# A change to a kernel

A Trainium2 kernel in Tile. Each change is traced through the code before it is run; then its result is given, and at the end why.

## The inputs

From the reference program:

~~~python
kernel_name = 'mk_adj_preln_d2_adj_512_c6f238'
~~~

The reference program's inputs, by name, type and shape:

~~~text
x: float32 [64, 256, 512]
adj: bool [64, 256, 256]
L0_gnn_map_w: float32 [512, 512]
L0_gnn_map_b: float32 [512]
L0_gnn_q_w: float32 [512, 512]
L0_gnn_q_b: float32 [512]
L0_gnn_k_w: float32 [512, 512]
L0_gnn_k_b: float32 [512]
L0_gnn_gcn_map_w: float32 [512, 512]
L0_gnn_gcn_map_b: float32 [512]
L0_gnn_gcn_W: float32 [64, 64]
L1_gnn_Wq: float32 [512, 256]
L1_gnn_Wk: float32 [512, 256]
L1_gnn_Wv: float32 [512, 256]
L1_gnn_Wo: float32 [256, 512]
L1_gnn_bo: float32 [512]
~~~

## The kernel

This version passes the check below. Parts that the changes do not touch are left out, as marked.

~~~python
from contextlib import ExitStack
import concourse.bass as bass
import concourse.tile as tile
from concourse import mybir
from concourse.masks import make_identity
from concourse._compat import with_exitstack
F32 = mybir.dt.float32
BF16 = mybir.dt.bfloat16
I32 = mybir.dt.int32
U8 = mybir.dt.uint8
AF = mybir.ActivationFunctionType
ALU = mybir.AluOpType
AX = mybir.AxisListType
BIG = 2.0 ** 100
LN_EPS = 1e-5
COS_EPS = 1e-8
THRESHOLD = 0.1
SUM_MAX = 2.0 ** 60
class Weights:
    def __init__(self, nc, const, a):
        P, D, DH = 128, a["x"].shape[2], 64
        self.nc, self.const, self.a = nc, const, a
        self.ident = const.tile([P, P], F32, name="ident")
        make_identity(nc, self.ident)
        self.wm, self.bm = self.load_w("map_wT", "wm"), self.load_b("map_b", "bm")
        self.gt = const.tile([P, P], F32, name="gt")
        nc.vector.memset(self.gt, 0.0)
        for j in range(2):
            nc.scalar.dma_start(out=self.gt[j * DH:(j + 1) * DH, j * DH:(j + 1) * DH], in_=a["gcn_WT"])
        self.gb = const.tile([P, D // P], F32, name="gb")
        nc.scalar.dma_start(out=self.gb, in_=a["gcn_map_b"].rearrange("(c p) -> p c", p=P))
        self.ident_b = const.tile([P, P], BF16, name="ident_b")
        nc.vector.tensor_copy(self.ident_b, self.ident)
        self.ones = const.tile([P, DH], F32, name="ones")
        nc.vector.memset(self.ones, 1.0)
        self.blk32 = const.tile([P, 32], F32, name="blk32")
        nc.vector.memset(self.blk32, 0.0)
        self.sel = const.tile([P, 2, P], F32, name="sel")
        for j in range(2):
            nc.vector.memset(self.blk32[j * DH:(j + 1) * DH, j * 16:(j + 1) * 16], 1.0)
            for k in range(2):
                r = 32 * k + 16 * j
                nc.vector.tensor_add(self.sel[:, k, j * DH:(j + 1) * DH], self.ident[:, r:r + 1].to_broadcast([P, DH]),
                                     self.ident[:, r + DH:r + DH + 1].to_broadcast([P, DH]))
        self.wc = const.tile([P, D // P, D], F32, name="wc")
        self.bc = const.tile([P, D], F32, name="bc")
    def load_w(self, key, name):
        ap = self.a[key]
        t = self.const.tile([128, ap.shape[0] // 128, ap.shape[1]], F32, name=name)
        self.nc.gpsimd.dma_start(out=t, in_=ap.rearrange("(c p) f -> p c f", p=128))
        return t
    def load_seven(self, key, name):
        ap = self.a[key]
        half = ap.shape[0] // 2
        t = self.const.tile([128, 7, half // 128, half], F32, name=name)
        for n, (i, j) in enumerate(((0, 0), (1, 0), (1, 1), (0, 1))):
            block = ap[i * half:(i + 1) * half, j * half:(j + 1) * half]
            self.nc.gpsimd.dma_start(out=t[:, n], in_=block.rearrange("(c p) f -> p c f", p=128))
        return t
    def finish_seven(self, t):
        sub = self.nc.vector.tensor_sub
        sub(t[:, 5], t[:, 2], t[:, 3])
        sub(t[:, 3], t[:, 3], t[:, 0])
        sub(t[:, 4], t[:, 2], t[:, 3])
        sub(t[:, 6], t[:, 1], t[:, 4])
    def load_b(self, key, name):
        ap = self.a[key]
        t = self.const.tile([128, ap.shape[0] // 128], F32, name=name)
        self.nc.scalar.dma_start(out=t, in_=ap.rearrange("(c p) -> p c", p=128))
        return t
    def load_rest(self):
        self.wq, self.bq = self.load_seven("q_wT", "wq"), self.load_b("q_b", "bq")
        self.wk, self.bk = self.load_seven("k_wT", "wk"), self.load_b("k_b", "bk")
        self.wv1 = self.load_w("Wv", "wv1")
        self.wq1, self.wk1 = self.load_w("Wq", "wq1"), self.load_w("Wk", "wk1")
        self.wo1 = self.load_w("Wo", "wo1")
        bo = self.a["bo"]
        self.bo_b = self.const.tile([128, bo.shape[0]], F32, name="bo_b")
        self.nc.gpsimd.dma_start(out=self.bo_b, in_=bass.AP(tensor=bo.tensor, offset=bo.offset,
                                                            ap=[[0, 128], [1, bo.shape[0]]]))
    def load_folded(self, gws):
        gw = self.a["gcn_map_w"].rearrange("(c p) f -> p c f", p=128)
        for k, t in enumerate(gws):
            self.nc.gpsimd.dma_start(out=t, in_=gw[:, 2 * k:2 * k + 2, :])
    def fold(self, gws, gbb, bank):
        nc, P = self.nc, 128
        NKC = self.wc.shape[1]
        nc.vector.tensor_copy(gbb, self.gb[:, :, None].to_broadcast([P, NKC, P]))
        p = bank("p_bc", [P, NKC * P])
        for k in range(NKC):
            nc.tensor.matmul(p[:, k * P:(k + 1) * P], gbb[:, k, :], self.gt, start=True, stop=True)
        nc.vector.tensor_copy(self.bc, p)
        for c in range(NKC):
            p = bank(f"p_wc{c}", [P, NKC * P])
            for k in range(NKC):
                nc.tensor.matmul(p[:, k * P:(k + 1) * P], gws[k // 2][:, k % 2, c * P:(c + 1) * P], self.gt,
                                 start=True, stop=True)
            nc.vector.tensor_copy(self.wc[:, c, :], p)
@with_exitstack
def fast_path(ctx, tc, a, w, chk, out):
    nc = tc.nc
    x, adj = a["x"], a["adj"]
    B, S, D = x.shape
    P, DH = 128, 64
    H0, NKC = D // DH, D // P
    INNER = a["Wq"].shape[1]
    NIC = INNER // P
    NT = S // P
    SCALE = DH ** -0.5
    io = ctx.enter_context(tc.tile_pool(name="io", bufs=4))
    sb2 = ctx.enter_context(tc.tile_pool(name="sb2", bufs=2))
    sb1 = ctx.enter_context(tc.tile_pool(name="sb1", bufs=1))
    small = ctx.enter_context(tc.tile_pool(name="small", bufs=4))
    ring = ctx.enter_context(tc.tile_pool(name="ring", bufs=8, space=bass.MemoryType.PSUM))
# ... lines 115 to 117 left out
    def bank(name, shape=(P, 2, S), dtype=F32):
        return ring.tile(list(shape), dtype, tag="bank", name=name)
    class Graph:
        pass
    def load(i):
        g = Graph()
        g.i, g.last, g.e, g.d = i, i == B - 1, {}, {}
        g.xs = io.tile([P, NT, D], F32, tag="xs", name=f"xs{i}")
        nc.sync.dma_start(out=g.xs, in_=x_t[i])
        g.ad = io.tile([P, NT, S], U8, tag="ad", name=f"ad{i}", bufs=3)
        nc.sync.dma_start(out=g.ad, in_=adj_t[i])
        return g
    def moments(g, tag):
        st = small.tile([P, NT, 6], F32, tag="st", name=f"st{tag}")
        g.mv = small.tile([P, NT, 2], F32, tag="mv", name=f"mv{tag}")
        for t in range(NT):
            nc.vector.bn_stats(st[:, t, :], g.xs[:, t, :])
            nc.vector.bn_aggr(g.mv[:, t, :], st[:, t, :])
        g.rs = small.tile([P, NT], F32, tag="rs", name=f"rs{tag}")
        nc.vector.tensor_scalar_add(g.rs, g.mv[:, :, 1], LN_EPS)
    def deviations(g):
        nc.scalar.activation(g.rs, g.rs, AF.Sqrt)
        nc.vector.reciprocal(g.rs, g.rs)
    def normalized(g, tag):
        g.xn = []
        for t in range(NT):
            xn = sb2.tile([P, D], F32, tag="xn", name=f"xn{tag}_{t}")
            nc.vector.tensor_scalar(xn, g.xs[:, t, :], g.mv[:, t, 0:1], g.rs[:, t:t + 1],
                                    op0=ALU.subtract, op1=ALU.mult)
            g.xn.append(xn)
    def turned(g, tag):
        hT = sb2.tile([P, NKC, S], F32, tag="hT", name=f"hT{tag}")
        for t, xn in enumerate(g.xn):
            p = bank(f"p_t{tag}_{t}", [P, NKC, P])
            for c in range(NKC):
                nc.tensor.transpose(p[:, c, :], xn[:, c * P:(c + 1) * P], w.ident)
            nc.scalar.activation(hT[:, :, t * P:(t + 1) * P], p, AF.Relu)
        return hT
    def features_first(wt, src, ms, name):
        p = bank(name)
        nk = wt.shape[1]
        for n, m in enumerate(ms):
            for c in range(nk):
                nc.tensor.matmul(p[:, n, :], wt[:, c, m * P:(m + 1) * P], src[:, c, :],
                                 start=(c == 0), stop=(c == nk - 1))
        return p
    HC = NKC // 2
    def left_factors(src, name):
        a = [src[:, HC * k:HC * (k + 1), t * P:(t + 1) * P] for t in range(2) for k in range(2)]
        ss = sb1.tile([P, 4, HC, P], F32, tag="ss", name=f"ss{name}")
        nc.gpsimd.tensor_add(ss[:, 0], a[2], a[3])
        nc.gpsimd.tensor_sub(ss[:, 1], ss[:, 0], a[0])
        nc.gpsimd.tensor_sub(ss[:, 2], a[0], a[2])
        nc.gpsimd.tensor_sub(ss[:, 3], a[1], ss[:, 1])
        return a + [ss[:, k] for k in range(4)]
    def seven_products(left, wt, bias, dst, name):
        a11, a12, a21, a22, s1, s2, s3, s4 = left
        opened = set()
        def product(p, region, block, src):
            for f in range(HC):
                for c in range(HC):
                    nc.tensor.matmul(region[:, f, :], wt[:, block, c, f * P:(f + 1) * P], src[:, c, :],
                                     start=p not in opened, stop=True, skip_group_check=True)
                    opened.add(p)
        def biased(region, features, what):
            t = sb2.tile([P, HC, P], F32, tag=f"u{what}", name=f"u{what}{name}")
            for f in range(HC):
                m = HC * features + f
                nc.scalar.activation(t[:, f, :], region[:, f, :], AF.Identity, bias=bias[:, m:m + 1])
            return t
        def out(tokens, features, x, y):
            nc.vector.tensor_add(dst[:, HC * features:HC * (features + 1), tokens * P:(tokens + 1) * P], x, y)
        p24 = bank(f"{name}_24", [P, 2, HC, P])
        product("24", p24[:, 0], 1, a12)
        product("24", p24[:, 1], 6, a22)
        p2 = biased(p24[:, 0], 0, 2)
        p4 = biased(p24[:, 1], 0, 4)
        yield
        pz = bank(f"{name}_z", [P, HC, P])
        product("z", pz, 0, a11)
        out(0, 0, pz, p2)
        p53 = bank(f"{name}_53", [P, 2, HC, P])
        product("53", p53[:, 0], 3, s1)
        product("53", p53[:, 1], 2, s4)
        p5 = biased(p53[:, 0], 1, 5)
        yield
        product("z", pz, 4, s2)
        u4 = sb2.tile([P, HC, P], F32, tag="uu", name=f"uu{name}")
        nc.vector.tensor_add(u4, pz, p5)
        out(0, 1, p53[:, 1], u4)
        yield
        product("z", pz, 5, s3)
        out(1, 1, pz, p5)
        out(1, 0, pz, p4)
    def edges(g):
        g.adb = sb1.tile([P, NT, S], BF16, tag="adb", name=f"adb{g.i}")
        nc.gpsimd.tensor_copy(g.adb, g.ad)
        g.keep = small.tile([P, NT], F32, tag="keep", name=f"keep{g.i}")
        nc.gpsimd.tensor_scalar(g.keep, g.ad[:, :, 0], -1.0, 1.0, op0=ALU.mult, op1=ALU.add)
    def masks(g):
        pa = bank(f"p_a{g.i}", [P, NT, S], BF16)
        for j in range(NT):
            for t in range(NT):
                nc.tensor.transpose(pa[:, j, t * P:(t + 1) * P], g.adb[:, t, j * P:(j + 1) * P], w.ident_b)
        g.mask0 = sb2.tile([P, NT * S], BF16, tag="mask0", name=f"mask0_{g.i}")
        g.mask1 = sb2.tile([P, NT * S], BF16, tag="mask1", name=f"mask1_{g.i}", bufs=3)
        paf = pa.rearrange("p j q -> p (j q)")
        nc.scalar.copy(g.mask1, paf)
        nc.scalar.activation(g.mask0, paf, AF.Copy, scale=-1.0, bias=1.0)
    def mapped(g):
        g.mT = sb1.tile([P, NKC, S], F32, tag="mT", name=f"mT{g.i}")
        g.sq = []
        for n in range(NKC // 2):
            p = features_first(w.wm, g.hT, (2 * n, 2 * n + 1), f"p_m{g.i}_{n}")
            for m in (2 * n, 2 * n + 1):
                nc.vector.tensor_scalar_add(g.mT[:, m, :], p[:, m - 2 * n, :], w.bm[:, m:m + 1])
            sq = sb2.tile([P, 2, S], F32, tag="sq", name=f"sq{g.i}_{n}")
            nc.scalar.activation(sq, g.mT[:, 2 * n:2 * n + 2, :], AF.Square)
            g.sq.append(sq)
        g.left = left_factors(g.mT, f"q{g.i}")
    def messages(g, t):
        if t == 0:
            g.sem = sb2.tile([P, NT, D], F32, tag="sem", name=f"sem{g.i}")
        p = bank(f"p_s{g.i}_{t}", [P, D])
        for c in range(NKC):
            nc.tensor.matmul(p, g.hT[:, c, t * P:(t + 1) * P], w.wc[:, c, :], start=(c == 0), stop=(c == NKC - 1))
        nc.vector.tensor_add(g.sem[:, t, :], p, w.bc)
    def norms(g):
        p = bank(f"p_n{g.i}", [P, S])
        for c in range(NKC):
            nc.tensor.matmul(p[32 * c:32 * (c + 1), :], w.blk32, g.sq[c // 2][:, c % 2, :], start=True, stop=True)
        return p
    def lengths(g, p):
        g.rn = sb1.tile([P, S], F32, tag="rn", name=f"rn{g.i}")
        nc.vector.tensor_scalar_max(g.rn, p, COS_EPS * COS_EPS)
    def spread(g):
        ps = [bank(f"p_b{g.i}_{h}") for h in range(2)]
        for k in range(2):
            for h in range(2):
                r = slice(h * DH, (h + 1) * DH)
                nc.tensor.matmul(ps[h][:, k, :], w.sel[r, k, :], g.rn[r, :], start=True, stop=True)
        g.nT = sb1.tile([P, NKC, S], F32, tag="nT", name=f"nT{g.i}")
        for h in range(2):
            c = slice(2 * h, 2 * h + 2)
            nc.vector.tensor_mul(g.nT[:, c, :], g.mT[:, c, :], ps[h])
    def queries(g):
        g.qT = sb1.tile([P, NKC, S], F32, tag="qT", name=f"qT{g.i}")
        return seven_products(g.left, w.wq, w.bq, g.qT, f"p_q{g.i}")
    def keys(g):
        g.kT = sb1.tile([P, NKC, S], F32, tag="kT", name=f"kT{g.i}")
        return seven_products(g.left, w.wk, w.bk, g.kT, f"p_k{g.i}")
    def products(rows, cols, c, name):
        ps = [bank(f"{name}_{s}", [P, NT, S]) for s in range(2)]
        for j in range(NT):
            for s in range(2):
                h = slice(s * DH, (s + 1) * DH)
                nc.tensor.matmul(ps[s][:, j, :], rows[h, c, j * P:(j + 1) * P], cols[h, c, :], start=True, stop=True)
        return ps
    def exps(ps, mask, name):
        e = sb2.tile([P, 2, NT * S], F32, tag="e", name=f"e{name}", bufs=6)
        for s, p in enumerate(ps):
            nc.scalar.activation(e[:, s, :], p.rearrange("p j q -> p (j q)"), AF.Exp, scale=SCALE)
        nc.vector.tensor_mul(e, e, mask[:, None, :].to_broadcast([P, 2, NT * S]))
        return e
    def far(ps, e):
        for s, p in enumerate(ps):
            nc.vector.scalar_tensor_tensor(e[:, s, :], p.rearrange("p j q -> p (j q)"), THRESHOLD, e[:, s, :],
                                           op0=ALU.is_gt, op1=ALU.mult)
    def halves(e, name):
        d = sb2.tile([P, 2, S], F32, tag="d", name=f"d{name}", bufs=6)
        nc.gpsimd.tensor_add(d, e[:, :, :S], e[:, :, S:])
        return d
    def weighed(av, n, vs, q, h0):
        for j in range(NT):
            for s in range(2):
                nc.tensor.matmul(av[s * DH:(s + 1) * DH, n, :], vs[:, j, (h0 + s) * DH:(h0 + s + 1) * DH],
                                 q[:, s, j * S:(j + 1) * S], start=(j == 0), stop=(j == NT - 1))
    def far_off(g, c, co):
        far(co, g.e[c])
        if not g.last:
            for j in range(NT):
                nc.gpsimd.tensor_add(g.d[c], g.d[c], g.e[c][:, :, j * S:(j + 1) * S])
    def values(g, n):
        av = bank(f"av{g.i}_{n}")
        for c in (2 * n, 2 * n + 1):
            weighed(av, c - 2 * n, g.sem, g.e[c], 2 * c)
        nc.scalar.activation(g.avs[:, 2 * n:2 * n + 2, :], av, AF.Relu)
    def sums(g):
        sm = bank(f"sm{g.i}")
        for n in range(2):
            for k in range(4):
                c, s = 2 * n + k // 2, k % 2
                parts = [g.d[c][:, s, :]]
                if g.last:
                    parts += [g.e[c][:, s, j * S:(j + 1) * S] for j in range(NT)]
                for m, part in enumerate(parts):
                    nc.tensor.matmul(sm[32 * k:32 * (k + 1), n, :], w.ones[:, :32], part,
                                     start=(m == 0), stop=(m == len(parts) - 1))
        nc.scalar.activation(g.sms, sm, AF.Copy, accum_out=chk[:, g.i, 0:1])
    def sums_back(g):
        rt = bank(f"rt{g.i}", [P, NT, 2, P])
        for t in range(NT):
            for n in range(2):
                nc.tensor.transpose(rt[:, t, n, :], g.sms[:, n, t * P:(t + 1) * P], w.ident)
        r = small.tile([P, NT * H0], F32, tag="r", name=f"r{g.i}")
        nc.vector.reciprocal(r, rt.rearrange("p t n (k r) -> p (t n k) r", r=32)[:, :, 0])
        rc = small.tile([P, NT * H0], F32, tag="rc", name=f"rc{g.i}")
        nc.scalar.activation(rc, r, AF.Copy, accum_out=chk[:, g.i, 1:2])
        g.rk = small.tile([P, NT, H0], F32, tag="rk", name=f"rk{g.i}")
        for t in range(NT):
            nc.vector.tensor_scalar_mul(g.rk[:, t, :], r[:, t * H0:(t + 1) * H0], g.keep[:, t:t + 1])
    def heads_back(g):
        for t in range(NT):
            p = bank(f"p_l{g.i}_{t}", [P, NKC, P])
            for c in range(NKC):
                nc.tensor.transpose(p[:, c, :], g.avs[:, c, t * P:(t + 1) * P], w.ident)
            o = sb2.tile([P, H0, DH], F32, tag="o", name=f"o{g.i}_{t}")
            nc.vector.tensor_mul(o, p.rearrange("p c (h d) -> p (c h) d", d=DH),
                                 g.rk[:, t, :, None].to_broadcast([P, H0, DH]))
            nc.gpsimd.tensor_add(g.xs[:, t, :], g.xs[:, t, :], o.rearrange("p h d -> p (h d)"))
    def values1(b):
        av = bank(f"av1_{b.i}")
        for c in range(NIC):
            weighed(av, c, b.v, b.e1[c], 2 * c)
        b.avs1 = sb1.tile([P, NIC, S], F32, tag="avs1", name=f"avs1_{b.i}")
        nc.scalar.copy(b.avs1, av)
    def sums1(b):
        zb = bank(f"zb{b.i}")
        for c in range(NIC):
            for s in range(2):
                parts = [b.e1[c][:, s, j * S:(j + 1) * S] for j in range(NT)] if b.last else [b.d1[c][:, s, :]]
                for m, part in enumerate(parts):
                    nc.tensor.matmul(zb[s * DH:(s + 1) * DH, c, :], w.ones, part,
                                     start=(m == 0), stop=(m == len(parts) - 1))
        b.z = sb1.tile([P, NIC, S], F32, tag="z", name=f"z{b.i}")
        nc.scalar.activation(b.z, zb, AF.Copy, accum_out=chk[:, b.i, 2:3])
    def divided(b):
        rz = b.rz = sb1.tile([P, NIC, S], F32, tag="rz", name=f"rz{b.i}")
        nc.vector.reciprocal(rz, b.z)
        b.oT = sb1.tile([P, NIC, S], F32, tag="oT", name=f"oT{b.i}")
        nc.vector.tensor_mul(b.oT, b.avs1, rz)
    def result(b, t):
        p = bank(f"p_o{b.i}_{t}", [P, D])
        for c in range(NIC):
            nc.tensor.matmul(p, b.oT[:, c, t * P:(t + 1) * P], w.wo1[:, c, :], start=(c == 0), stop=(c == NIC - 1))
        nc.vector.tensor_add(b.xs[:, t, :], p, b.xs[:, t, :])
    def period(i):
        g = graphs.get(i) if i < B else None
        b, nx, n2 = graphs.get(i - 1), graphs.get(i + 1), graphs.get(i + 2)
        if g:
            spread(g)
            for c in range(NKC):
                g.e[c] = exps(products(g.kT, g.qT, c, f"sc0_{i}_{c}"), g.mask0, f"0_{i}_{c}")
                g.d[c] = halves(g.e[c], f"0_{i}_{c}")
        if nx:
            mapped(nx)
        co, sc = {}, {}
# ... lines 375 to 381 left out
        if b:
            b.e1 = [exps(sc[k], b.mask1, f"1_{b.i}_{k}") for k in range(NIC)]
# ... lines 384 to 388 left out
        if nx:
            messages(nx, 0)
            q = queries(nx)
            for _ in range(3):
                next(q)
            messages(nx, 1)
            next(q, None)
# ... lines 396 to 402 left out
        if g:
            g.avs = sb1.tile([P, NKC, S], F32, tag="wide", name=f"avs{i}")
            g.sms = sb1.tile([P, 2, S], F32, tag="sms", name=f"sms{i}")
# ... lines 406 to 412 left out
        if b:
            nc.scalar.activation(b.z, b.rz, AF.Copy, accum_out=chk[:, b.i, 3:4])
# ... lines 415 to 432 left out
        if b:
# ... lines 434 to 442 left out
        if nx:
            next(k, None)
# ... lines 445 to 447 left out
        if g:
            g.v = sb1.tile([P, NT, INNER], F32, tag="v", name=f"v{i}")
# ... lines 450 to 455 left out
            g.q1T = sb1.tile([P, NIC, S], F32, tag="q1T", name=f"q1T{i}")
            g.k1T = sb1.tile([P, NIC, S], F32, tag="k1T", name=f"k1T{i}")
            nc.scalar.copy(g.q1T, features_first(w.wq1, hT, range(NIC), f"p_q1{i}"))
            nc.scalar.copy(g.k1T, features_first(w.wk1, hT, range(NIC), f"p_k1{i}"))
        if n2:
            masks(n2)
            n2.hT = turned(n2, f"0_{n2.i}")
    with tc.manual_schedule():
        graphs = {0: load(0)}
        gws = [sb2.tile([P, 2, D], F32, tag="e", name=f"gw{k}", bufs=6) for k in range(2)]
# ... lines 466 to 468 left out
        def first(n):
            edges(graphs[n])
            moments(graphs[n], f"0_{n}")
            deviations(graphs[n])
            normalized(graphs[n], f"0_{n}")
            masks(graphs[n])
            graphs[n].hT = turned(graphs[n], f"0_{n}")
        first(0)
        g = graphs[0]
        mapped(g)
        w.fold(gws, sb2.tile([P, NKC, P], F32, tag="o", name="gbb"), bank)
        for t in (w.wq, w.wk):
            w.finish_seven(t)
# ... lines 482 to 485 left out
        messages(g, 0)
        messages(g, 1)
        q, k = queries(g), keys(g)
        for step in (q, k) * 4:
            next(step, None)
# ... lines 491 to 495 left out
def general_path(ctx, tc, a, w, out):
    nc = tc.nc
    x, adj = a["x"], a["adj"]
    B, S, D = x.shape
    P, DH = 128, 64
    H0, NKC = D // DH, D // P
    INNER = a["Wq"].shape[1]
    H1, NIC = INNER // DH, INNER // P
    NT = S // P
    SCALE = DH ** -0.5
    one = ctx.enter_context(tc.tile_pool(name="gone", bufs=1))
    wq = one.tile([P, NKC, D], F32, tag="gwq", name="gwq")
    nc.sync.dma_start(out=wq, in_=a["q_wT"].rearrange("(c p) f -> p c f", p=P))
    wk = one.tile([P, NKC, D], F32, tag="gwk", name="gwk")
    nc.sync.dma_start(out=wk, in_=a["k_wT"].rearrange("(c p) f -> p c f", p=P))
    two = ctx.enter_context(tc.tile_pool(name="gtwo", bufs=2))
    small = ctx.enter_context(tc.tile_pool(name="gsmall", bufs=4))
    ps2 = ctx.enter_context(tc.tile_pool(name="gps2", bufs=2, space=bass.MemoryType.PSUM))
    ps1 = ctx.enter_context(tc.tile_pool(name="gps1", bufs=4, space=bass.MemoryType.PSUM))
    blk = one.tile([P, P], F32, tag="gblk", name="gblk")
# ... lines 516 to 521 left out
    def bank(name, shape):
        return ps1.tile(shape, F32, tag="gbank", name=name)
    def norm_relu_T(xs, tag):
        hT = one.tile([P, NKC, S], F32, tag="ghT", name=f"ghT{tag}")
        for t in range(NT):
            st = small.tile([P, 6], F32, tag="gst", name=f"gst{tag}_{t}")
            mv = small.tile([P, 2], F32, tag="gmv", name=f"gmv{tag}_{t}")
            rs = small.tile([P, 1], F32, tag="grs", name=f"grs{tag}_{t}")
# ... lines 530 to 534 left out
            xn = two.tile([P, D], F32, tag="gxn", name=f"gxn{tag}_{t}")
# ... lines 536 to 540 left out
        return hT
    def features_first(wt, src, m, name):
        p = bank(name, [P, S])
        nk = wt.shape[1]
        for c in range(nk):
            nc.tensor.matmul(p, wt[:, c, m * P:(m + 1) * P], src[:, c, :], start=(c == 0), stop=(c == nk - 1))
        return p
    def tokens_first(wt, src, t, name):
        nk, width = wt.shape[1], wt.shape[2]
        p = bank(name, [P, width])
        for c in range(nk):
            nc.tensor.matmul(p, src[:, c, t * P:(t + 1) * P], wt[:, c, :], start=(c == 0), stop=(c == nk - 1))
        return p
    def exp_scores(neg, qT, kT, t, c0, name, sums=None):
        sc = ps2.tile([P, 2, 2, S], F32, tag="gsc", name=f"gsc{name}")
# ... lines 556 to 562 left out
        mx = small.tile([P, 2, 2], F32, tag="gmx", name=f"gmx{name}")
        nc.vector.tensor_reduce(mx, sc, AX.X, ALU.max)
        nc.vector.tensor_scalar_mul(mx, mx, -SCALE)
        e = two.tile([P, 2, 2, S], F32, tag="ge", name=f"ge{name}")
# ... lines 567 to 572 left out
    def mix(e, v, h0, name):
        eT = two.tile([P, 2, 2, NT, P], F32, tag="geT", name=f"geT{name}")
# ... lines 575 to 588 left out
    with tc.For_i(0, B) as b:
        xs = one.tile([P, NT, D], F32, tag="gxs", name="gxs")
        nc.sync.dma_start(out=xs, in_=x_t[:, bass.ds(b * NT, NT), :])
        ad = one.tile([P, NT, S], U8, tag="gad", name="gad")
        nc.sync.dma_start(out=ad, in_=adj_t[:, bass.ds(b * NT, NT), :])
        neg0 = one.tile([P, NT, S], BF16, tag="gneg0", name="gneg0")
        nc.gpsimd.tensor_scalar(neg0, ad, -BIG, 0.0, op0=ALU.mult, op1=ALU.add)
        neg1 = one.tile([P, NT, S], BF16, tag="gneg1", name="gneg1")
        nc.gpsimd.tensor_scalar(neg1, ad, -1.0, BIG, op0=ALU.add, op1=ALU.mult)
        keep = one.tile([P, NT], F32, tag="gkeep", name="gkeep")
        nc.gpsimd.tensor_scalar(keep, ad[:, :, 0], -1.0, 1.0, op0=ALU.mult, op1=ALU.add)
        hT = norm_relu_T(xs, "0")
        mT = one.tile([P, NKC, S], F32, tag="gmT", name="gmT")
        nT = one.tile([P, NKC, S], F32, tag="gnT", name="gnT")
        for m in range(NKC):
            p = features_first(w.wm, hT, m, f"gp_m{m}")
            nc.vector.tensor_scalar_add(mT[:, m, :], p, w.bm[:, m:m + 1])
        sem = one.tile([P, NT, H0, DH + 1], F32, tag="gsem", name="gsem")
        nc.gpsimd.memset(sem[:, :, :, DH:], 1.0)
        for t in range(NT):
            p = tokens_first(w.wc, hT, t, f"gp_s{t}")
            nc.vector.tensor_add(sem[:, t, :, :DH], p.rearrange("p (h d) -> p h d", d=DH),
                                 w.bc.rearrange("p (h d) -> p h d", d=DH))
        for m in range(NKC):
            sq = two.tile([P, S], F32, tag="gsq", name=f"gsq{m}")
# ... lines 614 to 616 left out
            rn = two.tile([P, S], F32, tag="grn", name=f"grn{m}")
# ... lines 618 to 621 left out
        qT = one.tile([P, NKC, S], F32, tag="gqT", name="gqT")
        kT = one.tile([P, NKC, S], F32, tag="gkT", name="gkT")
# ... lines 624 to 628 left out
        for t in range(NT):
            for g in range(H0 // 4):
                name = f"0_{t}_{g}"
                zs = small.tile([P, 4], F32, tag="gzs", name=f"gzs{name}")
                e = exp_scores(neg0, qT, kT, t, 2 * g, name, sums=zs)
                co = ps2.tile([P, 2, 2, S], F32, tag="gsc", name=f"gco{name}")
# ... lines 635 to 641 left out
                r = small.tile([P, 4], F32, tag="gr", name=f"gr{name}")
# ... lines 643 to 645 left out
                o = two.tile([P, 4, DH], F32, tag="go", name=f"go{name}")
# ... lines 647 to 650 left out
        hT = norm_relu_T(xs, "1")
        for t in range(NT):
            nc.gpsimd.tensor_add(xs[:, t, :], xs[:, t, :], w.bo_b)
        q1T = one.tile([P, NIC, S], F32, tag="gq1T", name="gq1T")
        k1T = one.tile([P, NIC, S], F32, tag="gk1T", name="gk1T")
# ... lines 656 to 658 left out
        v = one.tile([P, NT, H1, DH + 1], F32, tag="gv", name="gv")
# ... lines 660 to 663 left out
        for t in range(NT):
# ... lines 665 to 667 left out
            r = small.tile([P, 4], F32, tag="gr", name=f"gr{name}")
            nc.vector.reciprocal(r, av[:, :, DH])
            o = two.tile([P, 4, DH], F32, tag="go", name=f"go{name}")
# ... lines 671 to 675 left out
            oT = two.tile([P, NIC, P], F32, tag="goT", name=f"goT{name}")
# ... lines 677 to 680 left out
            y = two.tile([P, D], F32, tag="gy", name=f"gy{name}")
# ... lines 682 to 704 left out
):
# ... lines 706 to 708 left out
    P = 128
    const = ctx.enter_context(tc.tile_pool(name="const", bufs=1))
    w = Weights(nc, const, a)
    B = x.shape[0]
    chk = const.tile([P, B, 4], F32, name="chk")
    nc.vector.memset(chk, 0.0)
    fast_path(tc, a, w, chk, out)
    bad = const.tile([1, 1], I32, name="bad")
    with tc.tile_pool(name="fps", bufs=1, space=bass.MemoryType.PSUM) as psum:
        nc.vector.tensor_single_scalar(chk, chk, SUM_MAX, op=ALU.is_le)
        ok = const.tile([P, 1], F32, name="ok")
        nc.vector.tensor_reduce(ok, chk, AX.XY, ALU.min)
        p = psum.tile([1, P], F32, name="p_ok")
        nc.tensor.transpose(p, ok, w.ident)
        low = const.tile([1, 1], F32, name="low")
# ... lines 724 to 727 left out
_INS = ["x", "adj", "L0_gnn_map_w", "L0_gnn_map_b", "L0_gnn_q_w", "L0_gnn_q_b", "L0_gnn_k_w", "L0_gnn_k_b",
        "L0_gnn_gcn_map_w", "L0_gnn_gcn_map_b", "L0_gnn_gcn_W", "L1_gnn_Wq", "L1_gnn_Wk", "L1_gnn_Wv",
        "L1_gnn_Wo", "L1_gnn_bo"]
_TRANSPOSED = {"L0_gnn_map_w", "L0_gnn_q_w", "L0_gnn_k_w", "L0_gnn_gcn_W"}
def kernel(**inputs):
# ... lines 733 to 739 left out
    for name in _INS:
# ... lines 741 to 743 left out
        args.append(nc.dram_tensor(f"in_{name}_dram", a.shape, _mybir.dt.from_np(a.dtype), kind="ExternalInput").ap())
    o = nc.dram_tensor("out_0_dram", inputs["x"].shape, _mybir.dt.float32, kind="ExternalOutput").ap()
# ... lines 746 to 750 left out
~~~

## The check

Each version is built for the chip and then run in the instruction-level simulator with its race detector on. The run must end, and the outputs must be finite and agree with the reference within bounds. A version can fail by a data race, a semaphore race, a deadlock, NaN or inf, wrong values, a read of memory that it has not written, or a refusal by the build. The simulator fills memory that was never written with NaN and refuses most reads of bytes that still belong to an earlier tile. Tile gives a tile its slot at its first write; tiles of one tag take their slots in the order in which the code first writes them, while other ready work may be reordered; a deadlock over slots is found when the kernel is built.

## Change 1, to the kernel above

~~~diff
--- before.py
+++ after.py
@@ -17,12 +17,13 @@
 THRESHOLD = 0.1
 SUM_MAX = 2.0 ** 60
 class Weights:
+    BLOCKS = ((0, 0), (1, 0), (1, 1), (0, 1))
     def __init__(self, nc, const, a):
         P, D, DH = 128, a["x"].shape[2], 64
         self.nc, self.const, self.a = nc, const, a
         self.ident = const.tile([P, P], F32, name="ident")
         make_identity(nc, self.ident)
-        self.wm, self.bm = self.load_w("map_wT", "wm"), self.load_b("map_b", "bm")
+        self.wm, self.bm = self.load_seven("map_wT", "wm"), self.load_b("map_b", "bm")
         self.gt = const.tile([P, P], F32, name="gt")
         nc.vector.memset(self.gt, 0.0)
         for j in range(2):
@@ -42,7 +43,11 @@
                 r = 32 * k + 16 * j
                 nc.vector.tensor_add(self.sel[:, k, j * DH:(j + 1) * DH], self.ident[:, r:r + 1].to_broadcast([P, DH]),
                                      self.ident[:, r + DH:r + DH + 1].to_broadcast([P, DH]))
-        self.wc = const.tile([P, D // P, D], F32, name="wc")
+        self.two = const.tile([P, 2, 32], F32, name="two")
+        nc.vector.memset(self.two, 0.0)
+        for n in range(2):
+            nc.vector.memset(self.two[:, n, n:n + 1], 1.0)
+        self.wc = const.tile([P, 7, D // P // 2, D // 2], F32, name="wc")
         self.bc = const.tile([P, D], F32, name="bc")
     def load_w(self, key, name):
         ap = self.a[key]
@@ -53,7 +58,7 @@
         ap = self.a[key]
         half = ap.shape[0] // 2
         t = self.const.tile([128, 7, half // 128, half], F32, name=name)
-        for n, (i, j) in enumerate(((0, 0), (1, 0), (1, 1), (0, 1))):
+        for n, (i, j) in enumerate(self.BLOCKS):
             block = ap[i * half:(i + 1) * half, j * half:(j + 1) * half]
             self.nc.gpsimd.dma_start(out=t[:, n], in_=block.rearrange("(c p) f -> p c f", p=128))
         return t
@@ -82,20 +87,28 @@
         gw = self.a["gcn_map_w"].rearrange("(c p) f -> p c f", p=128)
         for k, t in enumerate(gws):
             self.nc.gpsimd.dma_start(out=t, in_=gw[:, 2 * k:2 * k + 2, :])
-    def fold(self, gws, gbb, bank):
+    def fold(self, gws, bank, put):
         nc, P = self.nc, 128
-        NKC = self.wc.shape[1]
+        NKC = self.gb.shape[1]
+        for c in range(NKC):
+            p = bank(f"p_wc{c}", [P, NKC * P])
+            for k in range(NKC):
+                nc.tensor.matmul(p[:, k * P:(k + 1) * P], gws[k // 2][:, k % 2, c * P:(c + 1) * P], self.gt,
+                                 start=True, stop=True)
+            put(c, p)
+    def fold_bias(self, gbb, bank):
+        nc, P = self.nc, 128
+        NKC = self.gb.shape[1]
         nc.vector.tensor_copy(gbb, self.gb[:, :, None].to_broadcast([P, NKC, P]))
         p = bank("p_bc", [P, NKC * P])
         for k in range(NKC):
             nc.tensor.matmul(p[:, k * P:(k + 1) * P], gbb[:, k, :], self.gt, start=True, stop=True)
         nc.vector.tensor_copy(self.bc, p)
-        for c in range(NKC):
-            p = bank(f"p_wc{c}", [P, NKC * P])
-            for k in range(NKC):
-                nc.tensor.matmul(p[:, k * P:(k + 1) * P], gws[k // 2][:, k % 2, c * P:(c + 1) * P], self.gt,
-                                 start=True, stop=True)
-            nc.vector.tensor_copy(self.wc[:, c, :], p)
+    def put_seven(self, c, p):
+        i, k = divmod(c, self.wc.shape[2])
+        half = self.wc.shape[3]
+        for j in range(2):
+            self.nc.vector.tensor_copy(self.wc[:, self.BLOCKS.index((i, j)), k, :], p[:, j * half:(j + 1) * half])
 @with_exitstack
 def fast_path(ctx, tc, a, w, chk, out):
     nc = tc.nc
@@ -146,7 +159,7 @@
                                     op0=ALU.subtract, op1=ALU.mult)
             g.xn.append(xn)
     def turned(g, tag):
-        hT = sb2.tile([P, NKC, S], F32, tag="hT", name=f"hT{tag}")
+        hT = sb1.tile([P, NKC, S], F32, tag="hT", name=f"hT{tag}")
         for t, xn in enumerate(g.xn):
             p = bank(f"p_t{tag}_{t}", [P, NKC, P])
             for c in range(NKC):
@@ -162,90 +175,91 @@
                                  start=(c == 0), stop=(c == nk - 1))
         return p
     HC = NKC // 2
-    def left_factors(src, name):
+    def left_factors(src, tag, name):
         a = [src[:, HC * k:HC * (k + 1), t * P:(t + 1) * P] for t in range(2) for k in range(2)]
-        ss = sb1.tile([P, 4, HC, P], F32, tag="ss", name=f"ss{name}")
+        ss = sb1.tile([P, 4, HC, P], F32, tag=tag, name=f"{tag}{name}")
         nc.gpsimd.tensor_add(ss[:, 0], a[2], a[3])
         nc.gpsimd.tensor_sub(ss[:, 1], ss[:, 0], a[0])
         nc.gpsimd.tensor_sub(ss[:, 2], a[0], a[2])
         nc.gpsimd.tensor_sub(ss[:, 3], a[1], ss[:, 1])
         return a + [ss[:, k] for k in range(4)]
-    def seven_products(left, wt, bias, dst, name):
+    def seven_products(left, wt, bias, dst, name, tokens_first=False):
         a11, a12, a21, a22, s1, s2, s3, s4 = left
         opened = set()
         def product(p, region, block, src):
-            for f in range(HC):
-                for c in range(HC):
+            for c in range(HC):
+                if tokens_first:
+                    nc.tensor.matmul(region, src[:, c, :], wt[:, block, c, :],
+                                     start=p not in opened, stop=True, skip_group_check=True)
+                    opened.add(p)
+                    continue
+                for f in range(HC):
                     nc.tensor.matmul(region[:, f, :], wt[:, block, c, f * P:(f + 1) * P], src[:, c, :],
                                      start=p not in opened, stop=True, skip_group_check=True)
                     opened.add(p)
+        shape = [P, HC * P] if tokens_first else [P, HC, P]
         def biased(region, features, what):
-            t = sb2.tile([P, HC, P], F32, tag=f"u{what}", name=f"u{what}{name}")
+            t = sb2.tile(shape, F32, tag=f"u{what}", name=f"u{what}{name}")
+            if tokens_first:
+                nc.vector.tensor_add(t, region, bias[:, features * HC * P:(features + 1) * HC * P])
+                return t
             for f in range(HC):
                 m = HC * features + f
                 nc.scalar.activation(t[:, f, :], region[:, f, :], AF.Identity, bias=bias[:, m:m + 1])
             return t
         def out(tokens, features, x, y):
-            nc.vector.tensor_add(dst[:, HC * features:HC * (features + 1), tokens * P:(tokens + 1) * P], x, y)
-        p24 = bank(f"{name}_24", [P, 2, HC, P])
+            if tokens_first:
+                d = dst[:, tokens, HC * P * features:HC * P * (features + 1)]
+            else:
+                d = dst[:, HC * features:HC * (features + 1), tokens * P:(tokens + 1) * P]
+            nc.vector.tensor_add(d, x, y)
+        p24 = bank(f"{name}_24", [P, 2] + shape[1:])
         product("24", p24[:, 0], 1, a12)
         product("24", p24[:, 1], 6, a22)
         p2 = biased(p24[:, 0], 0, 2)
         p4 = biased(p24[:, 1], 0, 4)
         yield
-        pz = bank(f"{name}_z", [P, HC, P])
+        pz = bank(f"{name}_z", shape)
         product("z", pz, 0, a11)
         out(0, 0, pz, p2)
-        p53 = bank(f"{name}_53", [P, 2, HC, P])
+        p53 = bank(f"{name}_53", [P, 2] + shape[1:])
         product("53", p53[:, 0], 3, s1)
         product("53", p53[:, 1], 2, s4)
         p5 = biased(p53[:, 0], 1, 5)
         yield
         product("z", pz, 4, s2)
-        u4 = sb2.tile([P, HC, P], F32, tag="uu", name=f"uu{name}")
+        u4 = sb2.tile(shape, F32, tag="uu", name=f"uu{name}")
         nc.vector.tensor_add(u4, pz, p5)
         out(0, 1, p53[:, 1], u4)
         yield
         product("z", pz, 5, s3)
         out(1, 1, pz, p5)
         out(1, 0, pz, p4)
+        yield
     def edges(g):
-        g.adb = sb1.tile([P, NT, S], BF16, tag="adb", name=f"adb{g.i}")
-        nc.gpsimd.tensor_copy(g.adb, g.ad)
+        adb = sb1.tile([P, NT, S], BF16, tag="adb", name=f"adb{g.i}")
+        nc.gpsimd.tensor_scalar(adb, g.ad, -1.0, 1.0, op0=ALU.mult, op1=ALU.add)
         g.keep = small.tile([P, NT], F32, tag="keep", name=f"keep{g.i}")
-        nc.gpsimd.tensor_scalar(g.keep, g.ad[:, :, 0], -1.0, 1.0, op0=ALU.mult, op1=ALU.add)
-    def masks(g):
-        pa = bank(f"p_a{g.i}", [P, NT, S], BF16)
-        for j in range(NT):
-            for t in range(NT):
-                nc.tensor.transpose(pa[:, j, t * P:(t + 1) * P], g.adb[:, t, j * P:(j + 1) * P], w.ident_b)
-        g.mask0 = sb2.tile([P, NT * S], BF16, tag="mask0", name=f"mask0_{g.i}")
-        g.mask1 = sb2.tile([P, NT * S], BF16, tag="mask1", name=f"mask1_{g.i}", bufs=3)
-        paf = pa.rearrange("p j q -> p (j q)")
-        nc.scalar.copy(g.mask1, paf)
-        nc.scalar.activation(g.mask0, paf, AF.Copy, scale=-1.0, bias=1.0)
+        nc.gpsimd.tensor_copy(g.keep, adb[:, :, 0])
+        g.mask = sb2.tile([P, NT, S], BF16, tag="mask", name=f"mask{g.i}", bufs=3)
+        for t in range(NT):
+            nc.sync.dma_start_transpose(out=g.mask[:, :, t * P:(t + 1) * P], in_=adb[:, t, :])
     def mapped(g):
         g.mT = sb1.tile([P, NKC, S], F32, tag="mT", name=f"mT{g.i}")
-        g.sq = []
-        for n in range(NKC // 2):
-            p = features_first(w.wm, g.hT, (2 * n, 2 * n + 1), f"p_m{g.i}_{n}")
-            for m in (2 * n, 2 * n + 1):
-                nc.vector.tensor_scalar_add(g.mT[:, m, :], p[:, m - 2 * n, :], w.bm[:, m:m + 1])
-            sq = sb2.tile([P, 2, S], F32, tag="sq", name=f"sq{g.i}_{n}")
-            nc.scalar.activation(sq, g.mT[:, 2 * n:2 * n + 2, :], AF.Square)
-            g.sq.append(sq)
-        g.left = left_factors(g.mT, f"q{g.i}")
-    def messages(g, t):
-        if t == 0:
-            g.sem = sb2.tile([P, NT, D], F32, tag="sem", name=f"sem{g.i}")
-        p = bank(f"p_s{g.i}_{t}", [P, D])
-        for c in range(NKC):
-            nc.tensor.matmul(p, g.hT[:, c, t * P:(t + 1) * P], w.wc[:, c, :], start=(c == 0), stop=(c == NKC - 1))
-        nc.vector.tensor_add(g.sem[:, t, :], p, w.bc)
+        return seven_products(g.left_h, w.wm, w.bm, g.mT, f"p_m{g.i}")
+    def squares(g):
+        g.sq = sb1.tile([P, NKC, S], F32, tag="sq", name=f"sq{g.i}")
+        for n in range(2):
+            c = slice(2 * n, 2 * n + 2)
+            nc.scalar.activation(g.sq[:, c, :], g.mT[:, c, :], AF.Square)
+        g.left_m = left_factors(g.mT, "sm", g.i)
+    def messages(g):
+        g.sem = sb2.tile([P, NT, D], F32, tag="sem", name=f"sem{g.i}")
+        return seven_products(g.left_h, w.wc, w.bc, g.sem, f"p_s{g.i}", tokens_first=True)
     def norms(g):
         p = bank(f"p_n{g.i}", [P, S])
         for c in range(NKC):
-            nc.tensor.matmul(p[32 * c:32 * (c + 1), :], w.blk32, g.sq[c // 2][:, c % 2, :], start=True, stop=True)
+            nc.tensor.matmul(p[32 * c:32 * (c + 1), :], w.blk32, g.sq[:, c, :], start=True, stop=True)
         return p
     def lengths(g, p):
         g.rn = sb1.tile([P, S], F32, tag="rn", name=f"rn{g.i}")
@@ -262,10 +276,10 @@
             nc.vector.tensor_mul(g.nT[:, c, :], g.mT[:, c, :], ps[h])
     def queries(g):
         g.qT = sb1.tile([P, NKC, S], F32, tag="qT", name=f"qT{g.i}")
-        return seven_products(g.left, w.wq, w.bq, g.qT, f"p_q{g.i}")
+        return seven_products(g.left_m, w.wq, w.bq, g.qT, f"p_q{g.i}")
     def keys(g):
         g.kT = sb1.tile([P, NKC, S], F32, tag="kT", name=f"kT{g.i}")
-        return seven_products(g.left, w.wk, w.bk, g.kT, f"p_k{g.i}")
+        return seven_products(g.left_m, w.wk, w.bk, g.kT, f"p_k{g.i}")
     def products(rows, cols, c, name):
         ps = [bank(f"{name}_{s}", [P, NT, S]) for s in range(2)]
         for j in range(NT):
@@ -273,12 +287,17 @@
                 h = slice(s * DH, (s + 1) * DH)
                 nc.tensor.matmul(ps[s][:, j, :], rows[h, c, j * P:(j + 1) * P], cols[h, c, :], start=True, stop=True)
         return ps
-    def exps(ps, mask, name):
+    def exps(ps, name):
         e = sb2.tile([P, 2, NT * S], F32, tag="e", name=f"e{name}", bufs=6)
         for s, p in enumerate(ps):
             nc.scalar.activation(e[:, s, :], p.rearrange("p j q -> p (j q)"), AF.Exp, scale=SCALE)
-        nc.vector.tensor_mul(e, e, mask[:, None, :].to_broadcast([P, 2, NT * S]))
         return e
+    def masked(e, mask, edges):
+        m = mask.rearrange("p j q -> p (j q)")[:, None, :].to_broadcast([P, 2, NT * S])
+        if edges:
+            nc.vector.scalar_tensor_tensor(e, m, 0.5, e, op0=ALU.is_lt, op1=ALU.mult)
+        else:
+            nc.vector.tensor_mul(e, e, m)
     def far(ps, e):
         for s, p in enumerate(ps):
             nc.vector.scalar_tensor_tensor(e[:, s, :], p.rearrange("p j q -> p (j q)"), THRESHOLD, e[:, s, :],
@@ -303,7 +322,7 @@
             weighed(av, c - 2 * n, g.sem, g.e[c], 2 * c)
         nc.scalar.activation(g.avs[:, 2 * n:2 * n + 2, :], av, AF.Relu)
     def sums(g):
-        sm = bank(f"sm{g.i}")
+        sm = bank(f"sm{g.i}", [P, S])
         for n in range(2):
             for k in range(4):
                 c, s = 2 * n + k // 2, k % 2
@@ -311,27 +330,26 @@
                 if g.last:
                     parts += [g.e[c][:, s, j * S:(j + 1) * S] for j in range(NT)]
                 for m, part in enumerate(parts):
-                    nc.tensor.matmul(sm[32 * k:32 * (k + 1), n, :], w.ones[:, :32], part,
-                                     start=(m == 0), stop=(m == len(parts) - 1))
+                    nc.tensor.matmul(sm[32 * k:32 * (k + 1), :], w.two[:, n, :], part,
+                                     start=(n == 0 and m == 0), stop=(n == 1 and m == len(parts) - 1))
         nc.scalar.activation(g.sms, sm, AF.Copy, accum_out=chk[:, g.i, 0:1])
     def sums_back(g):
-        rt = bank(f"rt{g.i}", [P, NT, 2, P])
-        for t in range(NT):
-            for n in range(2):
-                nc.tensor.transpose(rt[:, t, n, :], g.sms[:, n, t * P:(t + 1) * P], w.ident)
-        r = small.tile([P, NT * H0], F32, tag="r", name=f"r{g.i}")
-        nc.vector.reciprocal(r, rt.rearrange("p t n (k r) -> p (t n k) r", r=32)[:, :, 0])
-        rc = small.tile([P, NT * H0], F32, tag="rc", name=f"rc{g.i}")
+        rt = bank(f"rt{g.i}", [P, NT, P])
+        for t in range(NT):
+            nc.tensor.transpose(rt[:, t, :], g.sms[:, t * P:(t + 1) * P], w.ident)
+        r = small.tile([P, NT, 2, 4], F32, tag="r", name=f"r{g.i}")
+        nc.vector.reciprocal(r, rt.rearrange("p t (k n) -> p t n k", n=32)[:, :, :2, :])
+        rc = small.tile([P, NT, 2, 4], F32, tag="rc", name=f"rc{g.i}")
         nc.scalar.activation(rc, r, AF.Copy, accum_out=chk[:, g.i, 1:2])
         g.rk = small.tile([P, NT, H0], F32, tag="rk", name=f"rk{g.i}")
         for t in range(NT):
-            nc.vector.tensor_scalar_mul(g.rk[:, t, :], r[:, t * H0:(t + 1) * H0], g.keep[:, t:t + 1])
+            nc.vector.tensor_scalar_mul(g.rk[:, t, :], r[:, t].rearrange("p n k -> p (n k)"), g.keep[:, t:t + 1])
     def heads_back(g):
         for t in range(NT):
             p = bank(f"p_l{g.i}_{t}", [P, NKC, P])
             for c in range(NKC):
                 nc.tensor.transpose(p[:, c, :], g.avs[:, c, t * P:(t + 1) * P], w.ident)
-            o = sb2.tile([P, H0, DH], F32, tag="o", name=f"o{g.i}_{t}")
+            o = sb2.tile([P, H0, DH], F32, tag="xn", name=f"o{g.i}_{t}")
             nc.vector.tensor_mul(o, p.rearrange("p c (h d) -> p (c h) d", d=DH),
                                  g.rk[:, t, :, None].to_broadcast([P, H0, DH]))
             nc.gpsimd.tensor_add(g.xs[:, t, :], g.xs[:, t, :], o.rearrange("p h d -> p (h d)"))
@@ -352,25 +370,35 @@
         b.z = sb1.tile([P, NIC, S], F32, tag="z", name=f"z{b.i}")
         nc.scalar.activation(b.z, zb, AF.Copy, accum_out=chk[:, b.i, 2:3])
     def divided(b):
-        rz = b.rz = sb1.tile([P, NIC, S], F32, tag="rz", name=f"rz{b.i}")
-        nc.vector.reciprocal(rz, b.z)
-        b.oT = sb1.tile([P, NIC, S], F32, tag="oT", name=f"oT{b.i}")
-        nc.vector.tensor_mul(b.oT, b.avs1, rz)
+        nc.vector.reciprocal(b.z, b.z)
+        nc.vector.tensor_mul(b.avs1, b.avs1, b.z)
     def result(b, t):
         p = bank(f"p_o{b.i}_{t}", [P, D])
         for c in range(NIC):
-            nc.tensor.matmul(p, b.oT[:, c, t * P:(t + 1) * P], w.wo1[:, c, :], start=(c == 0), stop=(c == NIC - 1))
+            nc.tensor.matmul(p, b.avs1[:, c, t * P:(t + 1) * P], w.wo1[:, c, :], start=(c == 0), stop=(c == NIC - 1))
         nc.vector.tensor_add(b.xs[:, t, :], p, b.xs[:, t, :])
     def period(i):
         g = graphs.get(i) if i < B else None
         b, nx, n2 = graphs.get(i - 1), graphs.get(i + 1), graphs.get(i + 2)
+        def off_edges(cs):
+            for c in cs if g else ():
+                masked(g.e[c], g.mask, edges=False)
+                g.d[c] = halves(g.e[c], f"0_{i}_{c}")
         if g:
             spread(g)
             for c in range(NKC):
-                g.e[c] = exps(products(g.kT, g.qT, c, f"sc0_{i}_{c}"), g.mask0, f"0_{i}_{c}")
-                g.d[c] = halves(g.e[c], f"0_{i}_{c}")
+                g.e[c] = exps(products(g.kT, g.qT, c, f"sc0_{i}_{c}"), f"0_{i}_{c}")
+        off_edges(range(NKC - 1))
         if nx:
-            mapped(nx)
+            m, s = mapped(nx), messages(nx)
+            next(m)
+            next(m)
+        off_edges([NKC - 1])
+        if nx:
+            next(m)
+            next(s)
+            next(m)
+            squares(nx)
         co, sc = {}, {}
         for c in range(NKC):
             if g:
@@ -380,19 +408,19 @@
             if g and c < 2:
                 far_off(g, c, co[c])
         if b:
-            b.e1 = [exps(sc[k], b.mask1, f"1_{b.i}_{k}") for k in range(NIC)]
+            b.e1 = [exps(sc[k], f"1_{b.i}_{k}") for k in range(NIC)]
+            for k in range(NIC):
+                masked(b.e1[k], b.mask, edges=True)
             if not b.last:
                 b.d1 = [halves(b.e1[k], f"1_{b.i}_{k}") for k in range(NIC)]
         if g:
             far_off(g, 2, co[2])
             far_off(g, 3, co[3])
         if nx:
-            messages(nx, 0)
+            next(s)
             q = queries(nx)
-            for _ in range(3):
-                next(q)
-            messages(nx, 1)
-            next(q, None)
+            for step in (q, q, s, q, s, q):
+                next(step)
         if n2:
             edges(n2)
             moments(n2, f"0_{n2.i}")
@@ -402,7 +430,7 @@
             divided(b)
         if g:
             g.avs = sb1.tile([P, NKC, S], F32, tag="wide", name=f"avs{i}")
-            g.sms = sb1.tile([P, 2, S], F32, tag="sms", name=f"sms{i}")
+            g.sms = sb1.tile([P, S], F32, tag="sms", name=f"sms{i}")
             values(g, 0)
             values(g, 1)
             sums(g)
@@ -411,7 +439,7 @@
             k = keys(nx)
             next(k)
         if b:
-            nc.scalar.activation(b.z, b.rz, AF.Copy, accum_out=chk[:, b.i, 3:4])
+            nc.scalar.activation(b.z, b.z, AF.Copy, accum_out=chk[:, b.i, 3:4])
         if g:
             sums_back(g)
             heads_back(g)
@@ -430,6 +458,7 @@
             normalized(g, f"1_{i}")
         if nx:
             nc.scalar.activation(nx.rn, nx.rn, AF.Sqrt)
+        nc.scalar.activation(spare[:, 1:], spare[:, :1], AF.Exp)
         if b:
             for t in range(NT):
                 result(b, t)
@@ -441,7 +470,7 @@
             for t in range(NT):
                 nc.gpsimd.tensor_add(g.xs[:, t, :], g.xs[:, t, :], w.bo_b)
         if nx:
-            next(k, None)
+            next(k)
             nc.vector.reciprocal(nx.rn, nx.rn)
         if n2:
             normalized(n2, f"0_{n2.i}")
@@ -458,9 +487,13 @@
             nc.scalar.copy(g.q1T, features_first(w.wq1, hT, range(NIC), f"p_q1{i}"))
             nc.scalar.copy(g.k1T, features_first(w.wk1, hT, range(NIC), f"p_k1{i}"))
         if n2:
-            masks(n2)
-            n2.hT = turned(n2, f"0_{n2.i}")
+            normal_input(n2)
+    def normal_input(g):
+        g.hT = turned(g, f"0_{g.i}")
+        g.left_h = left_factors(g.hT, "sh", g.i)
     with tc.manual_schedule():
+        spare = small.tile([P, 2], F32, tag="spare", name="spare", bufs=1)
+        nc.vector.memset(spare, 0.0)
         graphs = {0: load(0)}
         gws = [sb2.tile([P, 2, D], F32, tag="e", name=f"gw{k}", bufs=6) for k in range(2)]
         w.load_folded(gws)
@@ -471,23 +504,28 @@
             moments(graphs[n], f"0_{n}")
             deviations(graphs[n])
             normalized(graphs[n], f"0_{n}")
-            masks(graphs[n])
-            graphs[n].hT = turned(graphs[n], f"0_{n}")
+            normal_input(graphs[n])
         first(0)
+        w.finish_seven(w.wm)
         g = graphs[0]
-        mapped(g)
-        w.fold(gws, sb2.tile([P, NKC, P], F32, tag="o", name="gbb"), bank)
-        for t in (w.wq, w.wk):
-            w.finish_seven(t)
+        m = mapped(g)
+        next(m)
+        next(m)
+        next(m)
+        w.fold(gws, bank, w.put_seven)
+        next(m)
+        squares(g)
+        w.fold_bias(sb2.tile([P, NKC, P], F32, tag="xn", name="gbb"), bank)
+        w.finish_seven(w.wc)
         p_n = norms(g)
         lengths(g, p_n)
         nc.scalar.activation(g.rn, g.rn, AF.Sqrt)
         nc.vector.reciprocal(g.rn, g.rn)
-        messages(g, 0)
-        messages(g, 1)
-        q, k = queries(g), keys(g)
-        for step in (q, k) * 4:
-            next(step, None)
+        for t in (w.wq, w.wk):
+            w.finish_seven(t)
+        q, k, s = queries(g), keys(g), messages(g)
+        for step in (s,) * 4 + (q, k) * 4:
+            next(step)
         if B > 1:
             first(1)
         for i in range(B + 1):
@@ -506,6 +544,11 @@
     one = ctx.enter_context(tc.tile_pool(name="gone", bufs=1))
     wq = one.tile([P, NKC, D], F32, tag="gwq", name="gwq")
     nc.sync.dma_start(out=wq, in_=a["q_wT"].rearrange("(c p) f -> p c f", p=P))
+    wm = one.tile([P, NKC, D], F32, tag="gwm", name="gwm")
+    nc.sync.dma_start(out=wm, in_=a["map_wT"].rearrange("(c p) f -> p c f", p=P))
+    wc = one.tile([P, NKC, D], F32, tag="gwc", name="gwc")
+    gws = [one.tile([P, 2, D], F32, tag=f"ggw{k}", name=f"ggw{k}") for k in range(2)]
+    w.load_folded(gws)
     wk = one.tile([P, NKC, D], F32, tag="gwk", name="gwk")
     nc.sync.dma_start(out=wk, in_=a["k_wT"].rearrange("(c p) f -> p c f", p=P))
     two = ctx.enter_context(tc.tile_pool(name="gtwo", bufs=2))
@@ -586,6 +629,7 @@
                     nc.tensor.matmul(av[:, j, :], eT[:, s, i, k, :], v[:, k, h0 + j, :],
                                      start=(k == 0), stop=(k == NT - 1))
         return av
+    w.fold(gws, bank, lambda c, p: nc.vector.tensor_copy(wc[:, c, :], p))
     with tc.For_i(0, B) as b:
         xs = one.tile([P, NT, D], F32, tag="gxs", name="gxs")
         nc.sync.dma_start(out=xs, in_=x_t[:, bass.ds(b * NT, NT), :])
@@ -601,12 +645,12 @@
         mT = one.tile([P, NKC, S], F32, tag="gmT", name="gmT")
         nT = one.tile([P, NKC, S], F32, tag="gnT", name="gnT")
         for m in range(NKC):
-            p = features_first(w.wm, hT, m, f"gp_m{m}")
+            p = features_first(wm, hT, m, f"gp_m{m}")
             nc.vector.tensor_scalar_add(mT[:, m, :], p, w.bm[:, m:m + 1])
         sem = one.tile([P, NT, H0, DH + 1], F32, tag="gsem", name="gsem")
         nc.gpsimd.memset(sem[:, :, :, DH:], 1.0)
         for t in range(NT):
-            p = tokens_first(w.wc, hT, t, f"gp_s{t}")
+            p = tokens_first(wc, hT, t, f"gp_s{t}")
             nc.vector.tensor_add(sem[:, t, :, :DH], p.rearrange("p (h d) -> p h d", d=DH),
                                  w.bc.rearrange("p (h d) -> p h d", d=DH))
         for m in range(NKC):
~~~

### Trace

1. The diff in order, with D=512, S=256, NT=2, NKC=4, HC=2 (read from shapes):
 - `BLOCKS` named; `wm` becomes a seven-block tile [128,7,2,256].
 - New const `two` [P,2,32]; `wc` becomes [P,7,2,256].
 - `fold` is split into `fold`, `fold_bias`, `put_seven`.
 - `hT` moves to bufs=1; `left_factors` takes tags `sm` and `sh`.
 - `seven_products` gains `tokens_first`, a c-outer loop and a final `yield`.
 - `edges` builds 1-adj and transposes it by DMA into `mask` (bufs=3); `masks` goes.
 - `mapped` and `messages` become generators; `squares` and a 4-chunk `sq` are new.
 - `exps` loses its mask; `masked` is new.
 - `sums` packs two columns per quadrant; `sums_back` has new indices.
 - `o` and `gbb` use tag `xn`; `divided` works in place.
 - The period is reordered; `spare` preloads Exp.
 - The general path gets its own `wm`, `wc` and fold.

2. Is every block of the new `wm` written? `load_seven` writes blocks 0..3. `w.finish_seven(w.wm)` writes 5, 3, 4, 6 before `m = mapped(g)` is first advanced. Yes.

3. Is `wc` complete? For c=0, `divmod(0,2)` = (0,0): j=0 goes to block 0, j=1 to `index((0,1))`=3, k=0. c=1: same blocks, k=1. c=3: i=1,k=1, to blocks 1 and 2. All four input blocks have both k. `w.finish_seven(w.wc)` precedes the first step of `s`. `fold_bias` writes `bc` before it too.

4. Accumulation flags with c outside. First trip c=0,f=0 has start and clears the bank's bits over all quadrants. c=0,f=1 has no start: its columns have clear bits, so it overwrites. c=1 adds to both. The second region of "24" finds its own columns clear and overwrites. For "z", blocks 4 and 5 add onto block 0, as the algorithm asks. The Trainium skill's PSUM page describes this idiom as sound for disjoint columns.

5. `tokens_first` shapes: lhsT `src[:, c, :]` is [128 features,128 tokens], rhs `wt[:, block, c, :]` is [128,256], region [128,256]. `bias[:, 256*features:...]` matches `bc` [P,512]. `dst[:, tokens, 256*features:...]` fits `sem` [P,2,512]. p2 and p4 use features 0, p5 uses features 1, and each output gets one bias. The DVE adds have one PSUM input each. Legal.

6. Generator counts. There are four yields. m in a period: 2+1+1 = 4. s: 1, 1, then two in `(q, q, s, q, s, q)` = 4; q = 4. Start: m 3+1, s 4, q and k 4 each. For k, the middle advances are left out; the final changed from `next(k, None)` to `next(k)`, which works on the fourth call thanks to the new last `yield`. The old code used four, since the default was needed there. No StopIteration is seen.

7. Tags `u2/u4/u5/uu`, bufs=2, under three generators. m.u4 is live from m1 to m4, s.u4 is written between m3 and m4: two live. q.u4 comes after m4, taking m's slot; s.u4 and q.u4 are two. k starts after both end. No slot cycle.

8. PSUM ring of 8. At the start m's `pz` is open while `fold` takes four banks: p24, z, 53, wc0..wc3 is seven. In a period s and q hold at most about five. The interleaved q,k pair opens six. No ninth first write stands before a needed release on the printed lines.

9. `hT` with one buffer. In period i nx.hT is read by m and s, all emitted before the layer-1 `turned`. n2's `turned` comes after `features_first(w.wk1, hT, ...)`. Start: s(0) finishes before `first(1)`. `sh` follows the same order, since `normal_input(n2)` is last. `sm` is rewritten in `squares(nx)` after k(g) ended a period earlier. `mT(nx)` is first written after `spread(g)` read the old one. These close.

10. `xn` shared with `o`: o's last reader is the GpSimd add into `xs`, emitted before `normalized(g, "1_i")`; `gbb` sits between `turned(0)` and `first(1)`. Both are clear.

11. Masks. `adb` = 1-adj; out[p,j,t*128+q] must be adb[q,t,j*128+p]. `in_=adb[:, t, :]` is [128,256], out is [128,2,128], so the 256 transposed rows fold into (j,p). It is bf16, SBUF destination, from SP, 128 partitions, destination offset 256·t bytes, and only SP transposes. The DMA page's constraints hold. The Trainium skill does not say how the call orders a 3-D output; (j,p) is the natural reading. `mask` live at `edges(n2)`: g, nx, n2 = 3, since b's last read is in `masked(b.e1[k], ...)` just before. `m < 0.5` equals adj, so the edge mask is right; `keep` copies 1-adj column 0.

12. `sums`: quadrant k starts at n=0,m=0 and stops at n=1. Do the four open groups clear each other? Clearing is per bank × quadrant, so no; `weighed` already interleaves two such groups. Row 32k+n holds the sum of head 4n+k, other rows are zero because `two` is zeroed. `r` is [P,NT,2,4], index n*4+k, matching `rk`. Only n<2 is inverted, so no 1/0.

13. `divided` in place: `z` is inverted, `avs1` scaled, then the ScalarE Copy over `b.z` is ordered by Tile after the multiply. `spare` is memset before its first Exp.

14. SBUF bytes per partition. Const: four seven-block tiles 57344, `wv1/wq1/wk1/wo1` 16384, the rest about 7168 plus `chk` and scalars, near 82016. io 17920. sb2: xn 4096, u* 8192, mask 3072, sem 8192, e 24576, d 12288 = 60416. sb1: hT, sm, sh, mT, sq, nT, qT, kT, wide 36864; adb, rn, sms 3072; avs1, z, v 6144; q1T, k1T 4096 = 50176. small about 1440. Total near 211970 against about 212,800. The growth is 12544 - 18432 + 7168 + 32 = 1312. It fits with some 800 bytes, if no unseen tag is large.

15. General path: `gwm`, `gwc` and two `ggw` add 24 KiB to a pool set far smaller, roughly 193 KiB in all. `w.fold(gws, bank, ...)` runs before the loop with `gws` loaded. `bc` is already written.

16. Names: `sm0` is now both a left-factor tile and a PSUM bank, and `p_wc0` appears in both paths. No printed rule says names must differ, so no fault rests on it.

17. Rounding: `mapped` by seven products shifts cosines near `THRESHOLD` by float noise only; a rare flip alters one weight.

18. Forecast: no fault was followed to its end. The riskiest new access is the DMA transpose into `g.mask[:, :, t * P:(t + 1) * P]`, closed by its legal dtype, size and single stream and by `bufs=3`; next is the tight space sum. The version is expected to pass.

Verdict before the run: it passes the check (chance of passing: 75 in 100).

### Result

The version passed the check.

## Why change 1 passed

A near version deadlocked:

~~~text
DeadlockException: Deadlock detected!
Tile u4p_k0_350 (needed by I-351, InstActivation from kernel.py::208) is waiting for a slot of tag 'u4' of pool 'sb2' (bufs=2); all of that tag's slots are held by u4p_q0_335, u4p_s0_321.
If the tiles on a line above must be live at the same time, raise bufs= for their tag or give some of them another tag.
  line 790, in kernel: with _tile.TileContext(nc) as tc:
~~~

From that version to this one:

~~~diff
--- before.py
+++ after.py
@@ -459,5 +459,5 @@
         if nx:
             nc.scalar.activation(nx.rn, nx.rn, AF.Sqrt)
-        nc.scalar.activation(spare, spare, AF.Exp)
+        nc.scalar.activation(spare[:, 1:], spare[:, :1], AF.Exp)
         if b:
             for t in range(NT):
@@ -493,5 +493,5 @@
         g.left_h = left_factors(g.hT, "sh", g.i)
     with tc.manual_schedule():
-        spare = small.tile([P, 1], F32, tag="spare", name="spare", bufs=1)
+        spare = small.tile([P, 2], F32, tag="spare", name="spare", bufs=1)
         nc.vector.memset(spare, 0.0)
         graphs = {0: load(0)}
@@ -525,5 +525,5 @@
             w.finish_seven(t)
         q, k, s = queries(g), keys(g), messages(g)
-        for step in (s, q, k) * 4:
+        for step in (s,) * 4 + (q, k) * 4:
             next(step)
         if B > 1:
~~~

The weakest place is tag `u4` (`sb2`, bufs=2). `p4` is written in a generator's first step and last read by `out(1, 0, pz, p4)` in its fourth, so each of `m`, `s`, `q`, `k` holds a `u4` slot throughout.

The near version ran `(s, q, k) * 4`: three `u4` tiles are wanted in the first round. The message names it: `u4p_k0_350` (I-351) waits, and `u4p_q0_335` and `u4p_s0_321` hold both slots. The likely closing of the cycle is that later ScalarE `p5` writes queue behind I-351. VectorE then stops at an add that needs `q`'s `p5`, ahead of the fourth-step adds that would free a slot.

`(s,) * 4 + (q, k) * 4` finishes `s` first, leaving two tiles. In the period the order is m, m, m, s, m, s, q, q, s, q, s, q. So `m` with `s`, then `s` with `q`, is the maximum of two, and `keys(nx)` starts after both end. `u2` is freed in the second step, so it is less exposed.

The rule, a tag's tiles live at once must not exceed its bufs, comes from the message. Tile found this deadlock while building, so nothing reached a chip.

The trace in hindsight. The forecast was right. Step 7 decides it, but only for the period. Its "under three generators" is false: `m`, `s`, `q` and `k` are four. Its "k starts after both end" is false at the start, where `(q, k) * 4` runs them together; two slots still suffice. Step 6 counted the start's advances without asking which tiles they hold at once.

Step 14 recounts correctly: growth 1312 bytes, about 211970 of about 212,800. Step 15's "roughly 193 KiB" rests on left-out lines, and steps 6, 8, 9 and 10 partly do. Step 11's (j,p) order was a guess. The pass settles that order in the simulator, the space and the repeated names of step 16, not the chip's behaviour.

To carry over. When a change interleaves generators that share a tag, count for every interleaving, prologue as well as loop, the tiles between first write and last read, and compare with bufs.
